# A change to a kernel

A Trainium2 kernel in Tile. Each change is traced through the code before it is run; then its result is given, and at the end why.

## The inputs

From the reference program:

~~~python
kernel_name = 'mk_sandwich_d2_jaxref_r8_67a172'
~~~

The reference program's inputs, by name, type and shape:

~~~text
L0_attn_x: float32 [16, 256, 128]
L0_attn_wq: float32 [128, 128]
L0_attn_wkv: float32 [256, 128]
L0_attn_wo: float32 [128, 128]
L0_attn_gamma: float32 [128]
L0_attn_beta: float32 [128]
L0_ffn_in_proj_w: float32 [384, 128]
L0_ffn_in_proj_b: float32 [384]
L0_ffn_out_w: float32 [128, 128]
L0_ffn_out_b: float32 [128]
L0_ffn_ln1_g: float32 [128]
L0_ffn_ln1_b: float32 [128]
L0_ffn_router_w: float32 [8, 128]
L0_ffn_router_b: float32 [8]
L0_ffn_w1: float32 [8, 128, 128]
L0_ffn_b1: float32 [8, 128]
L0_ffn_w2: float32 [8, 128, 128]
L0_ffn_b2: float32 [8, 128]
L0_ffn_ln2_g: float32 [128]
L0_ffn_ln2_b: float32 [128]
L1_attn_ln_g: float32 [128]
L1_attn_ln_b: float32 [128]
L1_attn_W_in: float32 [128, 256]
L1_attn_conv_w: float32 [128, 1, 4]
L1_attn_conv_b: float32 [128]
L1_attn_dt_w: float32 [128, 128]
L1_attn_dt_b: float32 [128]
L1_attn_B_w: float32 [128, 16]
L1_attn_C_w: float32 [128, 16]
L1_attn_log_A: float32 [128]
L1_attn_D_param: float32 [128]
L1_attn_W_out: float32 [128, 128]
L1_ffn_w1_w: float32 [512, 128]
L1_ffn_w1_s: float32 [512]
L1_ffn_w2_w: float32 [512, 128]
L1_ffn_w2_s: float32 [512]
L1_ffn_h1_w: float32 [512, 512]
L1_ffn_h1_s: float32 [512]
L1_ffn_h2_w: float32 [512, 512]
L1_ffn_h2_s: float32 [512]
L1_ffn_w3_w: float32 [128, 512]
L1_ffn_w3_s: float32 [128]
~~~

## The kernel

This version passes the check below. Parts that the changes do not touch are left out, as marked.

~~~python
import math
from contextlib import ExitStack, contextmanager
import concourse.bass as bass
import concourse.tile as tile
from concourse import mybir
from concourse.masks import make_identity
from concourse._compat import with_exitstack
F32 = mybir.dt.float32
F32R = mybir.dt.float32r
I32 = mybir.dt.int32
BF16 = mybir.dt.bfloat16
AF = mybir.ActivationFunctionType
ALU = mybir.AluOpType
AX = mybir.AxisListType
PSUM = bass.MemoryType.PSUM
P = 128
NS = 16
NH = 16
HD = 8
WIN = 16
NE = 8
DS = 16
KC = 4
G = 4
NG = NS // G
GN = G * P
EPS = 1e-5
BIG = 1e30
BK = 32
def bc(ap, dims):
    return bass.AP(ap.tensor, ap.offset, [list(ap.ap[0])] + [list(d) for d in dims])
@with_exitstack
def sandwich_kernel(ctx: ExitStack, tc: tile.TileContext, I: dict, out: bass.AP):
    nc = tc.nc
    V, S, PL, PE = nc.vector, nc.scalar, nc.gpsimd, nc.tensor
    x = I["x"]
    const = ctx.enter_context(tc.tile_pool(name="const", bufs=1))
    w_pool = [None]
    small = ctx.enter_context(tc.tile_pool(name="small", bufs=4))
    ps_mm = ctx.enter_context(tc.tile_pool(name="ps_mm", bufs=5, space=PSUM))
    ps_sc = ctx.enter_context(tc.tile_pool(name="ps_sc", bufs=2, space=PSUM))
    ps_x = ctx.enter_context(tc.tile_pool(name="ps_x", bufs=1, space=PSUM))
    def mm_tile():
        return ps_mm.tile([P, GN], F32, tag="mm", name="mm")
    def sc_tile():
        return ps_sc.tile([P, GN], F32, tag="sc", name="sc")
    @contextmanager
    def later():
        tc.trace_state.cur_priority += 10**6
        yield
        tc.trace_state.cur_priority -= 10**6
    X = const.tile([P, 2, NS, P], F32, name="X")
# ... lines 53 to 57 left out
    ident = const.tile([P, P], F32, name="ident")
    make_identity(nc, ident)
    mhalf = const.tile([P, NS], F32, name="mhalf")
    PL.memset(mhalf, -0.5)
    def load(name, shape=None, src=None, q=None, pool=None):
        pool = pool or w_pool[0]
        src = I[name] if src is None else src
        t = pool.tile(list(shape or src.shape), F32, name="c_" + name)
        (q or nc.sync).dma_start(out=t, in_=src)
        return t
    def load_row(name):
        n = I[name].shape[0]
        return load(name, [P, n], I[name].partition_broadcast(P))
    def load_col(name):
        return load(name, [P, 1], I[name].rearrange("(p o) -> p o", o=1))
    def pool(name, bufs=1, side="left", space=None):
        kw = {} if space is None else {"space": space}
        return tc.tile_pool(name=name, bufs=bufs, side=side, reuse_waits="tile", **kw)
    def weave(jobs, every=1, newest_first=False):
        jobs, active, t = list(jobs), [], 0
        while jobs or active:
            if jobs and t % every == 0:
                active.append(jobs.pop(0))
            for g in active[::-1] if newest_first else list(active):
                try:
                    next(g)
                except StopIteration:
                    active.remove(g)
            t += 1
            yield
    def merge(a, b, na, nb):
        for i in range(max(na, nb)):
            for g, n in ((a, na), (b, nb)):
                for _ in range((i + 1) * n // max(na, nb) - i * n // max(na, nb)):
                    next(g, None)
    def timeline(jobs):
        done, t = set(), 0
        while jobs:
            for job in list(jobs):
                name, first, before, g = job
                if t >= first and done.issuperset(before) and next(g, 0) == 0:
                    jobs.remove(job)
                    done.add(name)
            t += 1
            yield
    def run(g):
        for _ in g:
            pass
    def keep(v, base, ch, pattern):
        PL.affine_select(
            out=v, in_=v, compare_op=ALU.is_ge, fill=0.0, base=base, pattern=pattern, channel_multiplier=ch
        )
    def row(t, n=G):
        return bc(t, [[0, n], [1, P]])
    def moments(st, n, rs=None):
        m, var, t, r = (small.tile([P, n], F32, tag=f"{x}{n}", name=f"{x}{n}") for x in ("mom", "var", "tmp", "rs"))
        rs = r if rs is None else rs
        V.tensor_tensor(t, st[:, :, 1], st[:, :, 4], ALU.subtract)
        V.scalar_tensor_tensor(t, t, 0.25, t, ALU.mult, ALU.mult)
        V.tensor_tensor(var, st[:, :, 2], st[:, :, 5], ALU.add)
        V.scalar_tensor_tensor(var, var, 1.0 / P, t, ALU.mult, ALU.add)
        V.tensor_tensor(m, st[:, :, 1], st[:, :, 4], ALU.add)
        V.tensor_scalar(m, m, 0.5, None, ALU.mult)
        PL.tensor_scalar(rs, var, 1.0, EPS, ALU.mult, ALU.add)
        PL.tensor_tensor(rs, rs, mhalf[:, :n], ALU.pow)
        return m, var, rs
    def stats(src):
        n = len(src)
        st = small.tile([P, n, 6], F32, tag=f"st{n}", name="st")
# ... lines 127 to 130 left out
        mv = small.tile([P, n, 2], F32, tag=f"mv{n}", name="mv")
        for i in range(n):
            V.bn_aggr(mv[:, i, :], st[:, i, :])
        rs = small.tile([P, n], F32, tag=f"rs{n}", name="rs")
# ... lines 135 to 137 left out
    def apply_norm(dst, src, m, k, on_act=False):
        n = len(src)
        if on_act:
            nm = small.tile([P, n], F32, tag=f"nm{n}", name="nm")
            V.scalar_tensor_tensor(nm, m, -1.0, k, ALU.mult, ALU.mult)
        for i in range(n):
            if on_act:
                S.activation(dst[:, i, :], src[i], AF.Identity, bias=nm[:, i : i + 1], scale=k[:, i : i + 1])
            else:
                V.tensor_scalar(dst[:, i, :], src[i], m[:, i : i + 1], k[:, i : i + 1], ALU.subtract, ALU.mult)
    def blocks(t):
        return [t[:, i, :] for i in range(t.shape[1])]
    def norm(dst, src, on_act=False):
        m, _, rs = stats(blocks(src))
        apply_norm(dst, blocks(src), m, rs, on_act)
    def affine(t, g_row, b_row):
        PL.tensor_tensor(t, t, row(g_row), ALU.mult)
        PL.tensor_tensor(t, t, row(b_row), ALU.add)
    def transposed(src):
        ps = mm_tile()
        for i in range(G):
            PE.transpose(ps[:, i * P : (i + 1) * P], src[:, i, :], ident)
        return ps
    def g_tile(pool, tag, **kw):
        return pool.tile([P, G, P], F32, tag=tag, name=tag, **kw)
    def flat(t):
        return t.rearrange("p g d -> p (g d)")
    def residual(c, g, y, src=None):
        xs = X[:, c, g * G : (g + 1) * G, :]
        norm(y, y if src is None else src, on_act=True)
        PL.tensor_tensor(xs, xs, y, ALU.add)
    def block_mask(pool, size):
        t = pool.tile([P, P // size], F32, name="of_block")
        PL.memset(t, 1.0)
        keep(t, 0, 1, [[-size, P // size]])
        keep(t, size - 1, -1, [[size, P // size]])
        return t
    def head_mask(pool):
        heads = pool.tile([P, 2, 8], F32, name="heads")
        PL.memset(heads, 1.0)
        keep(heads, 0, 1, [[-64, 2], [-HD, 8]])
        keep(heads, HD - 1, -1, [[64, 2], [HD, 8]])
        t = pool.tile([P, 8], F32, name="of_head")
        V.tensor_reduce(t, heads.rearrange("p r h -> p h r"), AX.X, ALU.max)
        return t
    def block_ident(pool):
        one = pool.tile([P, BK], F32, name="id32")
        V.tensor_reduce(one, ident.rearrange("p (r i) -> p i r", i=BK), AX.X, ALU.max)
        four = pool.tile([P, 4, BK], BF16, name="id4")
        V.tensor_copy(four, bc(one, [[0, 4], [1, BK]]))
        return one, four
# ... lines 189 to 194 left out
    QW = BK + WIN
    QS = P + WIN
# ... lines 197 to 201 left out
    early = wa.tile([P, 1], F32, name="early")
    V.tensor_reduce(early, id32[:, 0:WIN], AX.X, ALU.max)
    oow_f = wa.tile([P, 4, QW], F32, name="oow_f")
# ... lines 205 to 209 left out
    oow1 = wa.tile([P, QW], F32, name="oow1")
    V.tensor_reduce(oow1, oow_f.rearrange("p r q -> p q r"), AX.X, ALU.max)
    oow = wa.tile([P, QW], BF16, name="oow")
    V.tensor_scalar(oow, oow1, 1.0, BIG, ALU.subtract, ALU.mult)
    carry = wa.tile([P, NS // 2, 4, 2, HD], F32, name="carry")
# ... lines 215 to 217 left out
        ps = sc_tile()[:, : 8 * QW].rearrange("p (h q) -> p h q", q=QW)
# ... lines 219 to 238 left out
    def messages(ps, tau, ve, s, h):
        for r in range(4):
            o = (s * NH + 4 * r + h) * QW
            PE.matmul(
                ps[r * BK : (r + 1) * BK, :, h, s, :],
                lhsT=ve[:, s, 4 * r + h].rearrange("p j d -> p (j d)"),
                rhs=tau[:, o : o + 2 * BK].rearrange("p (b q) -> p b q", q=BK),
                start=True,
                stop=True,
                tile_position=(0, r * BK),
                skip_group_check=True,
            )
    def gather(ps, msgT, c, pair):
        m1 = ad.tile([P, 2, 4, 8, HD], F32, tag="m1", name="m1", bufs=2)
        V.transpose(m1.rearrange("p b h j d -> p (b h j d)"), ps.rearrange("p b h s q -> p (b h s q)"))
        if c == 0:
            PL.tensor_copy(carry[:, pair], m1[:, 1, :, 3::4, :])
        else:
            first = m1[:, 0, :, 0::4, :]
            V.scalar_tensor_tensor(first, carry[:, pair], early, first, ALU.mult, ALU.add)
        for s in range(0, 8, 4):
            own = m1[:, 0, :, s + 1 : s + 4, :]
            V.scalar_tensor_tensor(own, m1[:, 1, :, s : s + 3, :], early, own, ALU.mult, ALU.add)
        V.transpose(msgT.rearrange("p s t -> p (s t)"), m1[:, 0].rearrange("p h j d -> p j h d"))
    def front(c, g, u):
        n0 = g * G
# ... lines 265 to 271 left out
        xn = ag.tile([P, G, P], F32, tag="xn", name="xn", bufs=3)
        apply_norm(xn, xin, m, rs)
        ps = transposed(xn)
        xT = g_tile(ag, "xT")
        S.copy(flat(xT), ps)
        q = ag.tile([P, G, QS], F32, tag="q", name="q")
        if c == 0:
            xa = ag.tile([WIN, G, P], F32, tag="xa", name="xa", bufs=1)
# ... lines 280 to 287 left out
            xaT = ag.tile([P, G * WIN], F32, tag="xaT", name="xaT")
# ... lines 289 to 292 left out
        ps = mm_tile()
        PE.matmul(ps, lhsT=wqT, rhs=flat(xT), start=True, stop=True)
# ... lines 295 to 299 left out
        ps = mm_tile()
        PE.matmul(ps, lhsT=wkT, rhs=flat(xT), start=True, stop=True)
# ... lines 302 to 307 left out
        for i in range(2):
            qe = ad.tile([P, 8, 2, QS], F32, tag="qe", name="qe")
# ... lines 310 to 317 left out
            ve = ad.tile([P, 2, NH, 4, HD], F32, tag="ve", name="ve")
# ... lines 319 to 328 left out
    def tail(c, g, u):
        ps = mm_tile()
        for j in range(G):
            PE.matmul(ps[:, j * P : (j + 1) * P], lhsT=u["msgT"][:, j, :], rhs=woT, start=True, stop=True)
        y = ag.tile([P, G, P], F32, tag="y", name="y")
        V.tensor_tensor(flat(y), ps, flat(u["xn"]), ALU.add)
        m, _, rs = stats(blocks(y))
        yield
        apply_norm(y, blocks(y), m, rs)
        affine(y, gamma, beta)
        yield
        m, _, rs = stats(blocks(y))
        yield
        apply_norm(y, blocks(y), m, rs, on_act=True)
        xs = X[:, c, g * G : (g + 1) * G, :]
        PL.tensor_tensor(xs, xs, y, ALU.add)
        yield
    HALF_DONE = 2 * (2 * NG + 1) + 4
    def window_attention():
        index = [(c, g) for c in range(2) for g in range(NG)]
        units = [{} for _ in index]
        fronts = [front(*i, u) for i, u in zip(index, units)]
        tails = []
        def advance():
            for t in list(tails):
                if next(t, 0) == 0:
                    tails.remove(t)
        for j in (0, 0, 1, 0):
            next(fronts[j])
        before = None
        for n in range(2 * len(units) + 1):
            i = n // 2
            for j in (i + 1, i + 2) if n % 2 else (i + 1,):
                if j < len(units):
                    next(fronts[j])
            now = None
            if n < 2 * len(units):
                now = units[i]["pairs"][n % 2] + (ad.tile([P, 2 * NH * QW + WIN], F32, tag="tau", name="tau"),)
                PL.memset(now[4][:, 2 * NH * QW :], 0.0)
            if before:
                pm = mm_tile().rearrange("p (b h s q) -> p b h s q", b=2, h=4, s=2)
            for s in range(2):
                for r in range(2):
                    if now:
                        scores(now[0], now[1], now[4], s, r)
                    if before:
                        for h in (2 * r, 2 * r + 1):
                            messages(pm, before[4], before[2], s, h)
                if s == 0:
                    advance()
                    yield
            if before:
                c, g = index[(n - 1) // 2]
                gather(pm, before[3], c, 2 * g + (n - 1) % 2)
            before = now
            advance()
            if n > 0 and n % 2 == 0:
                tails.append(tail(*index[i - 1], units[i - 1]))
            yield
        yield from weave(tails)
    sb = ExitStack()
    wb = sb.enter_context(pool("wb", 1, "right"))
    sh = ExitStack()
    bh0 = sh.enter_context(pool("bh0", 1, "right"))
    a_pool = [None]
    with later():
# ... lines 395 to 398 left out
        bv = wb.tile([P, P], F32, name="bv")
        V.tensor_copy(bv, bc(in_b[:, 2:3], [[0, P]]))
        ps = mm_tile()
        PE.matmul(ps[:, :P], lhsT=bv, rhs=outT, start=True, stop=True)
        V.tensor_tensor(x_b, x_b, ps[:, :P], ALU.add)
        same_block = wb.tile([P, 4, HD], F32, name="same_block")
        V.tensor_copy(same_block, bc(of_block, [[1, 4], [0, HD]]))
        half_of = wb.tile([P, 2], F32, name="half_of")
        V.tensor_reduce(half_of, id32.rearrange("p (a b) -> p a b", b=NS), AX.X, ALU.max)
        elsewhere = wb.tile([P, 2, NS], BF16, name="elsewhere")
        V.tensor_scalar(elsewhere, bc(half_of, [[1, 2], [0, NS]]), 1.0, BIG, ALU.subtract, ALU.mult)
    xb_h, xT_h = [], []
    def cross_tiles(pool):
        xb_h.append(pool.tile([P, NS, P], F32, name="xb"))
        xT_h.append(pool.tile([P, P, NS], F32, name="xTh"))
    cross_tiles(bh0)
    def cross_front(c, g):
        n0 = g * G
        xin = [X[:, c, n0 + i, :] for i in range(G)]
        m, _, rs = stats(xin)
        yield
        xb = xb_h[c][:, n0 : n0 + G, :]
        apply_norm(xb, xin, m, rs)
        ps = transposed(xb)
        S.copy(xT_h[c][:, :, n0 : n0 + G].rearrange("p t n -> p n t"), ps.rearrange("p (n t) -> p n t", t=P))
        PL.tensor_tensor(xb, xb, row(x_b), ALU.add)
        yield
    def cross_project(n):
        c, i = divmod(n, 4)
        xT = xT_h[c][:, i * BK : (i + 1) * BK, :].rearrange("p t n -> p (t n)")
        q, kT = (a_pool[0].tile([P, GN], F32, tag=t, name=t) for t in ("q", "kT"))
        for k, t in enumerate((q, kT)):
            ps = mm_tile()
            PE.matmul(ps, lhsT=inT[:, k * P : (k + 1) * P], rhs=xT, start=True, stop=True)
            S.activation(t, ps, AF.Identity, bias=in_b[:, k : k + 1])
        pv = mm_tile()
        for k in range(G):
            PE.matmul(
                pv[:, k * P : (k + 1) * P], lhsT=xT[:, k * P : (k + 1) * P], rhs=inT[:, 2 * P :], start=True, stop=True
            )
        return [
            {"out": xT_h[c][:, i * BK + 16 * t : i * BK + 16 * t + 16, :], "q": q, "kT": kT, "pv": pv, "t": t}
            for t in range(2)
        ]
    def cross_keys(u):
        ke = u["ke"] = a_pool[0].tile([P, 8, 2 * P], F32, tag="ke", name="ke")
        w = u["kT"][:, u["t"] * 2 * P : (u["t"] + 1) * 2 * P]
        for h in range(8):
            o, b = ke[:, h, :], of_head[:, h : h + 1]
            if h < 3:
                V.tensor_scalar(o, w, b, None, ALU.mult)
            elif h < 6:
                S.activation(o, w, AF.Copy, scale=b)
            else:
                PL.tensor_scalar(o, w, b, 1.0, ALU.mult, ALU.mult)
    def cross_blocks(u):
        ve = u["ve"] = a_pool[0].tile([P, 2, NH, 4, HD], F32, tag="ve", name="ve")
        for k in range(2):
            V.tensor_tensor(
                ve[:, k],
                bc(u["pv"][:, (2 * u["t"] + k) * P :], [[HD, NH], [0, 4], [1, HD]]),
                bc(of_block, [[0, NH], [1, 4], [0, HD]]),
                ALU.mult,
            )
    def cross_scores(u, r):
        if r == 0:
            u["at"] = a_pool[0].tile([P, 2, 2, 8, BK], F32, tag="at", name="at")
            u["ex"] = []
        rows = slice(r * 64, (r + 1) * 64)
        ps = sc_tile().rearrange("p (i h k) -> p i h k", i=2, k=BK)
        PE.matmul(
            ps.rearrange("p i h k -> p (i h) k"),
            lhsT=id4.rearrange("p j i -> p (j i)"),
            rhs=bc(elsewhere, [[0, 16], [1, BK]]),
            start=True,
            stop=False,
            skip_group_check=True,
        )
        for i in range(2):
            for j in range(4):
                t0 = i * P + j * BK
                PE.matmul(
                    ps[j * BK : (j + 1) * BK, i],
                    lhsT=u["q"][rows, u["t"] * 2 * P + t0 : u["t"] * 2 * P + t0 + BK],
                    rhs=u["ke"][rows, :, t0 : t0 + BK],
                    start=False,
                    stop=True,
                    tile_position=(r * 64, j * BK),
                    skip_group_check=True,
                )
        pk = ps.rearrange("p i h k -> p (i h) k")
        mx = small.tile([P, 16], F32, tag="mx", name="mx")
        V.tensor_reduce(mx, pk, AX.X, ALU.max)
        ex = a_pool[0].tile([P, 16, BK], F32, tag="ex", name="ex")
        V.tensor_tensor(ex, pk, bc(mx, [[1, 16], [0, BK]]), ALU.subtract)
        S.activation(flat(ex), flat(ex), AF.Exp, scale=qk_scale)
        u["ex"].append(ex)
    def cross_turn(u, r):
        V.transpose(u["at"][:, r].rearrange("p i h q -> p (i h q)"), flat(u["ex"][r]))
    def cross_values(u):
        at, ve = u["at"], u["ve"]
        ps = mm_tile()
        for i in range(2):
            for h in range(4):
                for r in range(4):
                    o = (2 * h + i) * BK
                    PE.matmul(
                        ps[r * BK : (r + 1) * BK, o : o + BK],
                        lhsT=ve[:, i, 4 * r + h].rearrange("p j d -> p (j d)"),
                        rhs=at[:, r // 2, i, 4 * (r % 2) + h, :],
                        start=True,
                        stop=True,
                        tile_position=(0, r * BK),
                        skip_group_check=True,
                    )
        for r in range(4):
            PE.matmul(
                ps[r * BK : (r + 1) * BK, 256:512].rearrange("p (h i q) -> p i h q", i=2, q=BK),
                lhsT=same_block.rearrange("p j d -> p (j d)"),
                rhs=at[:, r // 2, :, 4 * (r % 2) : 4 * (r % 2) + 4, :],
                start=True,
                stop=True,
                tile_position=(0, r * BK),
                skip_group_check=True,
            )
        t1 = a_pool[0].tile([P, 2, 4, 8, HD], F32, tag="t1", name="t1")
        V.transpose(t1.rearrange("p a h j d -> p (a h j d)"), ps)
        rc = small.tile([P, 32], F32, tag="rc", name="rc")
        V.reciprocal(rc, bc(t1[:, 1], [[HD, 32]]))
        cn = u["cn"] = a_pool[0].tile([P, 4, 8, HD], F32, tag="cn", name="cn")
        PL.tensor_tensor(
            cn.rearrange("p h j d -> p (h j) d"),
            t1[:, 0].rearrange("p h j d -> p (h j) d"),
            bc(rc, [[1, 32], [0, HD]]),
            ALU.mult,
        )
    def cross_out(u):
        V.transpose(u["out"].rearrange("p t n -> p (t n)"), u["cn"].rearrange("p h j d -> p j h d"))
    CROSS_HALF = 2 * 8 + 3
    def cross_attention():
        u = cross_project(0)
        cross_keys(u[0])
        cross_blocks(u[0])
        for n in range(16 + 2):
            if n < 16:
                cross_scores(u[n], 0)
            if 0 < n < 17:
                cross_turn(u[n - 1], 1)
            if n + 1 < 16:
                if n % 2:
                    u += cross_project(n // 2 + 1)
                cross_keys(u[n + 1])
            if n > 1:
                cross_out(u[n - 2])
            yield
            if n < 16:
                cross_scores(u[n], 1)
                cross_turn(u[n], 0)
            if n + 1 < 16:
                cross_blocks(u[n + 1])
            if 0 < n < 17:
                cross_values(u[n - 1])
            yield
    def experts(c, g):
        n0 = g * G
        ps = mm_tile()
        for i in range(G):
            PE.matmul(ps[:, i * P : (i + 1) * P], lhsT=xT_h[c][:, :, n0 + i], rhs=outT, start=True, stop=True)
        h = bm.tile([P, G, P], F32, tag="h", name="h")
# ... lines 568 to 572 left out
        ps = transposed(h)
        hT = bm.tile([P, GN], F32, tag="hT", name="hT")
        S.activation(hT, ps, AF.Identity, bias=ln1_b, scale=ln1_g)
        yield
        ps = mm_tile()
# ... lines 578 to 581 left out
        pb, q, gt, sel, cnt = (
            small.tile([P, G, NE], F32, tag="r_" + n, name="r_" + n, bufs=2) for n in ("pb", "q", "gt", "sel", "cnt")
        )
        v = small.tile([P, G, 8], F32, tag="r_v", name="r_v", bufs=2)
        r1 = small.tile([P, G], F32, tag="r1", name="r1")
        of_e = [[1, G], [0, NE]]
        V.tensor_tensor(pb, ps[:, : G * NE].rearrange("p (i e) -> p i e", e=NE), bc(rout_b, [[0, G], [1, NE]]), ALU.add)
        V.tensor_reduce(r1, pb, AX.X, ALU.max)
        V.tensor_tensor(pb, pb, bc(r1, of_e), ALU.subtract)
        S.activation(flat(pb), flat(pb), AF.Exp)
        V.tensor_reduce(r1, pb, AX.X, ALU.add)
        V.reciprocal(r1, r1)
        V.tensor_tensor(pb, pb, bc(r1, of_e), ALU.mult)
        for i in range(G):
            V.max(v[:, i, :], pb[:, i, :])
        second = bc(v[:, 0, 1:2], [[8, G], [0, NE]])
        V.tensor_tensor(gt, pb, second, ALU.is_gt)
# ... lines 599 to 605 left out
        mask = small.tile([P, G, 2, NE], F32, tag="mask", name="mask", bufs=2)
# ... lines 607 to 610 left out
        ps = mm_tile()
        for i in range(G):
            PE.transpose(ps[: 2 * NE, i * P : (i + 1) * P], mask[:, i].rearrange("p k e -> p (k e)"), ident)
        mT = bm.tile([2 * NE, GN], F32R, tag="mT", name="mT")
        S.copy(mT, ps[: 2 * NE, :])
        off = bm.tile([NE, GN], BF16, tag="off", name="off")
        V.tensor_scalar(off, ps[:NE, :], 1.0, BIG, ALU.subtract, ALU.mult)
        yield
        acc = ps_x.tile([P, GN], F32, tag="acc", name="acc")
        PE.matmul(acc, lhsT=b2p, rhs=mT, start=True, stop=False)
        for e in range(NE + 1):
            if e < NE:
# ... lines 623 to 625 left out
                he = bm.tile([P, GN], F32, tag="he", name="he", bufs=3)
# ... lines 627 to 634 left out
        ps = mm_tile()
        for i in range(G):
            PE.transpose(ps[:, i * P : (i + 1) * P], hT[:, i * P : (i + 1) * P], ident)
        y = bm.tile([P, G, P], F32, tag="h", name="y")
# ... lines 639 to 646 left out
        apply_norm(y, blocks(y), m, rs, on_act=True)
        xs = X[:, c, n0 : n0 + G, :]
        PL.tensor_tensor(xs, xs, y, ALU.add)
        yield
    def chain(*gs):
        for g in gs:
            yield from g
    sx = ExitStack()
    a_pool[0] = sx.enter_context(pool("ba", 2, "right"))
    window = window_attention()
    for _ in range(HALF_DONE):
        next(window)
    cross = chain(weave([cross_front(0, g) for g in range(NG)]), cross_attention())
    merge(window, cross, 17, 14)
    run(window)
    sa.close()
    w1 = ctx.enter_context(pool("w1"))
    with pool("w1_tmp") as w1_tmp, later():
        w_pool[0] = w1
        ln_g, ln_b = load_col("ln_g"), load_col("ln_b")
        W_in = load("W_in")
        conv_w = load("conv_w")
        conv_b, D_col = load_col("conv_b"), load_col("D")
        dt_b = load_row("dt_b")
        dtB_w = w1.tile([P, P + DS], F32, name="dtB_w")
# ... lines 672 to 674 left out
        W_out = load("W_out")
        s1, s2, sh1, sh2 = (load(n) for n in ("s1", "s2", "sh1", "sh2"))
        s3 = load_col("s3")
        negA = load_row("log_A")
        S.activation(negA, negA, AF.Exp)
        V.tensor_scalar(negA, negA, -1.0, None, ALU.mult)
        TS = 16
        HALF = (8, 4, 2, 1)
        min_f = w1_tmp.tile([P, 4, P], F32, name="min_f")
        mout_f = w1_tmp.tile([P, 4 * 64 + P], F32, name="mout_f")
        mg = w1.tile([P, 4, 64], F32, name="mg")
# ... lines 686 to 706 left out
        same = w1.tile([P, 8], F32, name="same")
# ... lines 708 to 710 left out
        m_in = w1.tile([P, 4, P], F32R, name="m_in")
        m_out = w1.tile([P, 4 * 64 + P], F32R, name="m_out")
        m_same = w1.tile([P, 8, TS], F32R, name="m_same")
# ... lines 714 to 716 left out
        C_rep = w1.tile([P, 8, DS], F32, name="C_rep")
# ... lines 718 to 730 left out
    b2 = wm.tile([2 * NE, P], F32, name="b2")
    for i in range(2):
        nc.gpsimd.dma_start(out=b2[i * NE : (i + 1) * NE, :], in_=I["b2"])
    b2p = wm.tile([2 * NE, P], F32R, name="b2p")
    b2l = wm.tile([2 * NE, P], F32, name="b2l")
    is_hi = wm.tile([2 * NE, 2], F32, name="is_hi")
# ... lines 737 to 743 left out
    of_expert = wm.tile([NE, NE, P], BF16, name="of_expert")
    V.tensor_copy(of_expert, bc(ident[0:NE, 0:NE], [[1, NE], [0, P]]))
    after_first = wm.tile([P, G, NE], F32, name="after_first")
    PL.memset(after_first, 1.0)
    PL.memset(after_first[:, :, 0:1], 0.0)
    cross_tiles(bh1)
    merge(weave([cross_front(1, g) for g in range(NG)]), cross, 6, 6 + 14 - 14)
    for _ in range(CROSS_HALF - 14):
        next(cross)
    first = [(("E", i // NG, i % NG), 5 * i, (), experts(i // NG, i % NG)) for i in range(2 * NG)]
    rounds = timeline(first)
    merge(cross, rounds, 17, 20)
    run(cross)
    sx.close()
    sh.close()
    with (
        pool("b2", 2, "right") as b2,
        pool("bg", 2, "right") as bg,
        pool("bd", 1, "right") as bd,
    ):
        x_tail = b2.tile([P, NS, KC - 1], F32, name="x_tail", bufs=1)
        states = b2.tile([P, 2, P], F32, name="states", bufs=1)
        rs_h = [b2.tile([P, NS], F32, name=f"rs_h{c}", bufs=1) for c in range(2)]
        xs_q, sz_q = {}, {}
        PL.memset(x_tail, 0.0)
        def ssm_in(c, g):
            n0 = g * G
            if g % 2 == 0:
                for of, t in ((xs_q, "xs"), (sz_q, "sz")):
                    of[c, g // 2] = b2.tile([P, 8, P], F32, tag=t, name=t)
            xin = [X[:, c, n0 + i, :] for i in range(G)]
            m, var, rs = stats(xin)
            V.tensor_copy(rs_h[c][:, n0 : n0 + G], rs)
            k = small.tile([P, G], F32, tag="k4", name="k4")
            V.tensor_tensor(k, rs, rs, ALU.mult)
            V.tensor_tensor(k, k, var, ALU.mult)
            PL.tensor_scalar(k, k, 1.0, EPS, ALU.mult, ALU.add)
            PL.tensor_tensor(k, k, mhalf[:, :G], ALU.pow)
            V.tensor_tensor(k, k, rs, ALU.mult)
            yield
            xl = bg.tile([P, G, P], F32, tag="xl", name="xl", bufs=1)
            apply_norm(xl, xin, m, k)
            yield
            ps = transposed(xl)
            xT = g_tile(bg, "xT")
            S.activation(flat(xT), ps, AF.Identity, bias=ln_b, scale=ln_g)
            yield
            xp = bg.tile([P, G, KC - 1 + P], F32, tag="xp", name="xp")
            ps = mm_tile()
            PE.matmul(ps, lhsT=W_in[:, 0:P], rhs=flat(xT), start=True, stop=True)
            PL.tensor_copy(xp[:, :, 0 : KC - 1], x_tail[:, n0 : n0 + G, :])
            S.copy(xp[:, :, KC - 1 :], ps.rearrange("p (g t) -> p g t", t=P))
            if c == 0:
                PL.tensor_copy(x_tail[:, n0 : n0 + G, :], xp[:, :, P : P + KC - 1])
            ps = mm_tile()
            PE.matmul(ps, lhsT=W_in[:, P : 2 * P], rhs=flat(xT), start=True, stop=True)
            S.activation(flat(sz_q[c, g // 2][:, n0 % 8 : n0 % 8 + G, :]), ps, AF.Silu)
            cv = g_tile(bg, "cv")
            V.tensor_scalar(cv, xp[:, :, 0:P], conv_w[:, 0:1], conv_b, ALU.mult, ALU.add)
            for k_ in range(1, KC):
                V.scalar_tensor_tensor(cv, xp[:, :, k_ : k_ + P], conv_w[:, k_ : k_ + 1], cv, ALU.mult, ALU.add)
            S.activation(
                xs_q[c, g // 2][:, :, (g % 2) * 64 : (g % 2) * 64 + 64].rearrange("p k (n t) -> p n k t", t=TS),
                cv.rearrange("p n (k t) -> p n k t", t=TS),
                AF.Silu,
            )
            yield
        def ssm_quad(c, quad, q):
            sz = sz_q[c, q][:, :, quad * 64 : quad * 64 + 64]
            xs = xs_q[c, q][:, quad * 4 : quad * 4 + 4, :]
            xs_k = flat(xs)
            pd = [sc_tile() for _ in range(2)]
            v = bd.tile([P, 2, 2, P], F32, tag="sp_v", name="sp_v")
            for i in range(4):
                o = pd[i // 2][:, (i % 2) * 144 : (i % 2) * 144 + 144]
                PE.matmul(o, lhsT=xs[:, i, :], rhs=dtB_w, start=True, stop=True)
                if i % 2:
                    V.tensor_tensor(
                        v[:, i // 2], bc(pd[i // 2], [[144, 2], [1, P]]), bc(dt_b, [[0, 2], [1, P]]), ALU.add
                    )
            v = v.rearrange("p a b d -> p (a b d)")
            e, w = (bd.tile([P, GN], F32, tag=t, name=t) for t in ("sp_e", "sp_w"))
            S.activation(e, v, AF.Abs)
            S.activation(e, e, AF.Exp, scale=-1.0)
            Bm = bd.tile([P, 4, 8, DS], F32, tag="Bm", name="Bm")
            for i in range(2):
                V.tensor_tensor(
                    Bm[:, 2 * i : 2 * i + 2, :, :],
                    bc(pd[i][:, P:], [[144, 2], [0, 8], [1, DS]]),
                    bc(same, [[0, 2], [1, 8], [0, DS]]),
                    ALU.mult,
                )
            ps = mm_tile()
            PE.matmul(ps[0:DS, :], lhsT=B_w, rhs=xs_k, start=True, stop=True)
            BT = bd.tile([DS, 4, P], F32, tag="BT", name="BT")
            S.copy(flat(BT), ps[0:DS, :])
            ps = mm_tile()
            PE.matmul(ps, lhsT=C_rep, rhs=xs_k, start=True, stop=True)
            CT = bd.tile([DS, 4, P], F32, tag="CT", name="CT")
            S.copy(flat(CT), ps[0:DS, :])
            Cm = bd.tile([P, 4, P], F32, tag="Cm", name="Cm")
            V.tensor_tensor(
                Cm.rearrange("p k (n t) -> p k n t", t=TS),
                ps.rearrange("p (k n t) -> p k n t", n=8, t=TS),
                bc(same, [[0, 4], [1, 8], [0, TS]]),
                ALU.mult,
            )
            yield
            V.tensor_scalar(w, e, 1.0, None, ALU.add)
            V.scalar_tensor_tensor(e, w, 1.0, e, ALU.subtract, ALU.subtract)
            S.activation(w, w, AF.Ln)
            V.scalar_tensor_tensor(v, v, 0.0, e, ALU.max, ALU.subtract)
            PL.tensor_tensor(v, v, w, ALU.add)
            dtA = bd.tile([P, GN], F32, tag="dtA", name="dtA")
            V.scalar_tensor_tensor(
                dtA.rearrange("p (k d) -> p k d", d=P), v.rearrange("p (k d) -> p k d", d=P), 0.0, row(negA),
                ALU.max, ALU.mult,
            )
            ah, al = (bd.tile([P, GN], F32R, tag=t, name=t) for t in ("ah", "al"))
            S.copy(ah, dtA)
            V.tensor_tensor(al, dtA, ah.bitcast(F32), ALU.subtract)
            yield
# ... lines 866 to 868 left out
            u = bd.tile([P, 4, P], F32, tag="u", name="u")
# ... lines 870 to 873 left out
            Gm = bd.tile([P, 4, 4 * 64 + P], F32, tag="Gm", name="Gm")
# ... lines 875 to 882 left out
            V.tensor_tensor(
                Gm[:, :, 256:], ps.rearrange("p (k t) -> p k t", t=P), bc(ident, [[0, 4], [1, P]]), ALU.mult
            )
            yield
            vs = [None] * 4
            for i in (3, 0, 1, 2):
                ps = mm_tile()
                PE.matmul(ps, lhsT=m_in[:, i, :], rhs=ah, start=True, stop=False)
                PE.matmul(ps, lhsT=m_in[:, i, :], rhs=al, start=False, stop=True)
                t = vs[i] = bd.tile([P, 4, P], F32, tag=f"v{i}", name=f"v{i}")
                S.activation(flat(t), ps, AF.Exp)
                PL.tensor_tensor(t, t, u, ALU.mult)
            ps = mm_tile()
            PE.matmul(ps, lhsT=flat(m_same), rhs=ah, start=True, stop=False)
            PE.matmul(ps, lhsT=flat(m_same), rhs=al, start=False, stop=True)
            dec = bd.tile([P, 4, P], F32, tag="dec", name="dec")
            S.activation(flat(dec), ps, AF.Exp)
            yield
            ps = mm_tile()
# ... lines 902 to 909 left out
            Hs = bd.tile([P, 4, P], F32, tag="H", name="H")
            first = c == 0 and quad == 0
            H = [None if first else states[:, q, :]] + [Hs[:, i, :] for i in range(4)]
# ... lines 913 to 918 left out
            pr = bd.tile([P, 4, 4 * 64 + P], F32, tag="pr", name="pr")
            y = bd.tile([P, 4, P], F32, tag="y", name="y")
            for i in range(4):
                ps = mm_tile()
                cols = slice(i * P, (i + 1) * P)
                PE.matmul(ps[:, :384], lhsT=ah[:, cols], rhs=m_out, start=True, stop=False)
                PE.matmul(ps[:, :384], lhsT=al[:, cols], rhs=m_out, start=False, stop=True)
                E = bd.tile([P, 384], F32, tag="E", name="E", bufs=2)
                S.activation(E, ps[:, :384], AF.Exp)
                ps = mm_tile()
# ... lines 929 to 934 left out
                PE.matmul(ps[:, 384:512], lhsT=u[:, i, :], rhs=Gm[:, i, 256:384], start=True, stop=True)
                n_pr = 256
                if H[i] is not None:
                    PE.matmul(ps[:, 256:384], lhsT=H[i], rhs=Cm[:, i, :], start=True, stop=True)
                    n_pr = 384
                V.tensor_tensor(pr[:, i, :n_pr], ps[:, :n_pr], E[:, :n_pr], ALU.mult)
                V.scalar_tensor_tensor(y[:, i, :], xs[:, i, :], D_col, ps[:, 384:512], ALU.mult, ALU.add)
                if H[i] is None:
                    PL.memset(pr[:, i, 256:384], 0.0)
            V.tensor_copy(states[:, q, :], H[4])
            PL.tensor_tensor(y, y, pr[:, :, 256:], ALU.add)
# ... lines 946 to 957 left out
        def ssm_out(c, g):
            n0 = g * G
            ps = mm_tile()
            for j in range(G):
                PE.matmul(ps[:, j * P : (j + 1) * P], lhsT=sz_q[c, g // 2][:, n0 % 8 + j, :], rhs=W_out, start=True, stop=True)
            y = g_tile(bg, "y")
            for j in range(G):
                V.scalar_tensor_tensor(
                    y[:, j, :], X[:, c, n0 + j, :], rs_h[c][:, n0 + j : n0 + j + 1], ps[:, j * P : (j + 1) * P],
                    ALU.mult, ALU.add,
                )
            m, _, rs = stats(blocks(y))
            yield
            apply_norm(y, blocks(y), m, rs, on_act=True)
            xs = X[:, c, n0 : n0 + G, :]
            PL.tensor_tensor(xs, xs, y, ALU.add)
            yield
        TW = {"tw1T": (1, 4 * P), "tw2T": (1, 4 * P), "th1T": (4, 4 * P), "th2T": (4, 4 * P), "tw3T": (4, P)}
        def tern_src(n):
            return I[n].rearrange("(k p) o -> p k o", p=P)
        twr = {n: tw_pool.tile([P, k, o], F32R, name="r_" + n) for n, (k, o) in TW.items()}
        rest = const.tile([P, sum(k for k, _ in TW.values())], F32, name="rest")
        wide_bits = const.tile([1, 1], I32, name="wide_bits")
        n_rest = [0]
        def ternary():
            for i, (n, (k, o)) in enumerate(TW.items()):
                for j in range(k):
                    r, w = twr[n][:, j, :], raw_pool.tile([P, 4 * P], F32, tag="raw", name="raw")[:, :o]
# ... lines 986 to 997 left out
        def half(c, t):
            q4 = [("Q", c, q, i) for q in range(2) for i in range(2)]
            jobs = []
            for g in range(NG):
                before = [("E", c, g)] if c == 0 else [("O", 0, g // 2 * 2 + i) for i in range(2)]
                jobs.append((("I", c, g), t, before, ssm_in(c, g)))
            for n, (_, _, q, i) in enumerate(q4):
                before = [("I", c, 2 * q), ("I", c, 2 * q + 1)] + q4[n - 1 : n]
                jobs.append((q4[n], t, before, ssm_quad(c, i, q)))
            for g in range(NG):
                jobs.append((("O", c, g), t, [("Q", c, g // 2, 1)], ssm_out(c, g)))
            return jobs
        first += half(0, 20) + [("T", 22, (), ternary())]
        run(rounds)
# ... lines 1012 to 1014 left out
        def ffn(c, g, exact):
            n0, d1 = g * G, dp[0]
            W = weights[exact]
# ... lines 1018 to 1024 left out
            if exact:
                xh, xl = (d1.tile([P, GN], F32R, tag=t, name=t) for t in ("xh", "xl"))
# ... lines 1027 to 1034 left out
            def product(ps, w, o, parts):
                n = len(parts) * len(parts[0])
                i = 0
                for k, xs in enumerate(parts):
                    for xp in xs:
                        PE.matmul(ps, lhsT=w[:, k, o * P : (o + 1) * P], rhs=xp, start=(i == 0), stop=(i == n - 1))
                        i += 1
            def layer(tag, bufs, unit, parts):
                if exact:
                    hi, lo = (d1.tile([P, 4, GN], F32R, tag=tag + t, name=tag + t, bufs=bufs) for t in "hl")
                    for o in range(4):
                        f = d1.tile([P, GN], F32, tag="f", name="f", bufs=2)
# ... lines 1047 to 1055 left out
                f = d1.tile([P, 4, GN], F32, tag=tag + "h", name=tag, bufs=bufs)
# ... lines 1057 to 1060 left out
            def gate(o, f, parts):
                pa, pb = mm_tile(), mm_tile()
                product(pa, W["tw1T"], o, parts)
                product(pb, W["tw2T"], o, parts)
                a = d1.tile([P, GN], F32, tag="a", name="a")
                S.activation(a, pa, AF.Silu, scale=s1[:, o : o + 1])
                V.scalar_tensor_tensor(f, pb, s2[:, o : o + 1], a, ALU.mult, ALU.mult)
            def hidden(wn, sc):
                def unit(o, f, parts):
                    ps = mm_tile()
                    product(ps, W[wn], o, parts)
                    S.activation(f, ps, AF.Gelu, scale=sc[:, o : o + 1])
                return unit
# ... lines 1074 to 1094 left out
        def last(exact):
            fs = [
                (("F", c, g), 8 * (c * NG + g), [("O", 1, g)] * c, ffn(c, g, exact)) for c in range(2) for g in range(NG)
            ]
            run(timeline(fs[::-1] + [j[:2] + ([n for n in j[2] if n[1] == 1],) + j[3:] for j in half(1, 0)]))
# ... lines 1100 to 1160 left out
def kernel(**inputs):
# ... lines 1162 to 1165 left out
    for name, a in _arrays(inputs).items():
        arrays[f"in_{name}"] = a
        aps[name] = nc.dram_tensor(f"in_{name}", a.shape, mybir.dt.from_np(a.dtype), kind="ExternalInput").ap()
    out = nc.dram_tensor("out_0", (NS, 2 * P, P), F32, kind="ExternalOutput").ap()
# ... lines 1170 to 1174 left out
~~~

## The check

Each version is built for the chip and then run in the instruction-level simulator with its race detector on. The run must end, and the outputs must be finite and agree with the reference within bounds. A version can fail by a data race, a semaphore race, a deadlock, NaN or inf, wrong values, a read of memory that it has not written, or a refusal by the build. The simulator fills memory that was never written with NaN and refuses most reads of bytes that still belong to an earlier tile. Tile gives a tile its slot at its first write; tiles of one tag take their slots in the order in which the code first writes them, while other ready work may be reordered; a deadlock over slots is found when the kernel is built.

## Change 1, to the kernel above

~~~diff
--- before.py
+++ after.py
@@ -59,6 +59,8 @@
     make_identity(nc, ident)
     mhalf = const.tile([P, NS], F32, name="mhalf")
     PL.memset(mhalf, -0.5)
+    e_base = const.tile([P, 1], F32, name="e_base")
+    PL.memset(e_base, math.e)
     def load(name, shape=None, src=None, q=None, pool=None):
         pool = pool or w_pool[0]
         src = I[name] if src is None else src
@@ -95,11 +97,16 @@
         while jobs:
             for job in list(jobs):
                 name, first, before, g = job
-                if t >= first and done.issuperset(before) and next(g, 0) == 0:
-                    jobs.remove(job)
-                    done.add(name)
+                if t >= first and done.issuperset(before):
+                    mark = next(g, 0)
+                    done.add(name if mark == 0 else mark)
+                    if mark == 0:
+                        jobs.remove(job)
             t += 1
             yield
+    def chain(*gs):
+        for g in gs:
+            yield from g
     def run(g):
         for _ in g:
             pass
@@ -343,7 +350,7 @@
         xs = X[:, c, g * G : (g + 1) * G, :]
         PL.tensor_tensor(xs, xs, y, ALU.add)
         yield
-    HALF_DONE = 2 * (2 * NG + 1) + 4
+    HALF_DONE = 2 * (2 * NG + 1) + 4 + 3
     def window_attention():
         index = [(c, g) for c in range(2) for g in range(NG)]
         units = [{} for _ in index]
@@ -383,7 +390,8 @@
             before = now
             advance()
             if n > 0 and n % 2 == 0:
-                tails.append(tail(*index[i - 1], units[i - 1]))
+                c, g = index[i - 1]
+                tails.append(chain(tail(c, g, units[i - 1]), cross_front(0, g) if c == 0 else ()))
             yield
         yield from weave(tails)
     sb = ExitStack()
@@ -419,6 +427,7 @@
         yield
         xb = xb_h[c][:, n0 : n0 + G, :]
         apply_norm(xb, xin, m, rs)
+        yield
         ps = transposed(xb)
         S.copy(xT_h[c][:, :, n0 : n0 + G].rearrange("p t n -> p n t"), ps.rearrange("p (n t) -> p n t", t=P))
         PL.tensor_tensor(xb, xb, row(x_b), ALU.add)
@@ -542,8 +551,7 @@
         for n in range(16 + 2):
             if n < 16:
                 cross_scores(u[n], 0)
-            if 0 < n < 17:
-                cross_turn(u[n - 1], 1)
+                cross_scores(u[n], 1)
             if n + 1 < 16:
                 if n % 2:
                     u += cross_project(n // 2 + 1)
@@ -551,13 +559,13 @@
             if n > 1:
                 cross_out(u[n - 2])
             yield
+            if 0 < n < 17:
+                cross_values(u[n - 1])
             if n < 16:
-                cross_scores(u[n], 1)
                 cross_turn(u[n], 0)
+                cross_turn(u[n], 1)
             if n + 1 < 16:
                 cross_blocks(u[n + 1])
-            if 0 < n < 17:
-                cross_values(u[n - 1])
             yield
     def experts(c, g):
         n0 = g * G
@@ -588,7 +596,7 @@
         V.tensor_tensor(pb, ps[:, : G * NE].rearrange("p (i e) -> p i e", e=NE), bc(rout_b, [[0, G], [1, NE]]), ALU.add)
         V.tensor_reduce(r1, pb, AX.X, ALU.max)
         V.tensor_tensor(pb, pb, bc(r1, of_e), ALU.subtract)
-        S.activation(flat(pb), flat(pb), AF.Exp)
+        PL.tensor_tensor(pb, bc(e_base, [[0, G], [0, NE]]), pb, ALU.pow)
         V.tensor_reduce(r1, pb, AX.X, ALU.add)
         V.reciprocal(r1, r1)
         V.tensor_tensor(pb, pb, bc(r1, of_e), ALU.mult)
@@ -648,16 +656,13 @@
         xs = X[:, c, n0 : n0 + G, :]
         PL.tensor_tensor(xs, xs, y, ALU.add)
         yield
-    def chain(*gs):
-        for g in gs:
-            yield from g
     sx = ExitStack()
     a_pool[0] = sx.enter_context(pool("ba", 2, "right"))
     window = window_attention()
     for _ in range(HALF_DONE):
         next(window)
-    cross = chain(weave([cross_front(0, g) for g in range(NG)]), cross_attention())
-    merge(window, cross, 17, 14)
+    cross = cross_attention()
+    merge(window, cross, 10, 10)
     run(window)
     sa.close()
     w1 = ctx.enter_context(pool("w1"))
@@ -674,6 +679,9 @@
         B_w, C_w = load("B_w"), load("C_w")
         W_out = load("W_out")
         s1, s2, sh1, sh2 = (load(n) for n in ("s1", "s2", "sh1", "sh2"))
+        for t in (W_in[:, P:], conv_w, conv_b, s1):
+            V.tensor_scalar(t, t, 0.5, None, ALU.mult)
+        V.tensor_tensor(s2, s2, s1, ALU.mult)
         s3 = load_col("s3")
         negA = load_row("log_A")
         S.activation(negA, negA, AF.Exp)
@@ -747,7 +755,7 @@
     PL.memset(after_first, 1.0)
     PL.memset(after_first[:, :, 0:1], 0.0)
     cross_tiles(bh1)
-    merge(weave([cross_front(1, g) for g in range(NG)]), cross, 6, 6 + 14 - 14)
+    merge(weave([cross_front(1, g) for g in range(NG)]), cross, 7, 4)
     for _ in range(CROSS_HALF - 14):
         next(cross)
     first = [(("E", i // NG, i % NG), 5 * i, (), experts(i // NG, i % NG)) for i in range(2 * NG)]
@@ -758,7 +766,7 @@
     sh.close()
     with (
         pool("b2", 2, "right") as b2,
-        pool("bg", 2, "right") as bg,
+        pool("bg", 1, "right") as bg,
         pool("bd", 1, "right") as bd,
     ):
         x_tail = b2.tile([P, NS, KC - 1], F32, name="x_tail", bufs=1)
@@ -797,16 +805,26 @@
                 PL.tensor_copy(x_tail[:, n0 : n0 + G, :], xp[:, :, P : P + KC - 1])
             ps = mm_tile()
             PE.matmul(ps, lhsT=W_in[:, P : 2 * P], rhs=flat(xT), start=True, stop=True)
-            S.activation(flat(sz_q[c, g // 2][:, n0 % 8 : n0 % 8 + G, :]), ps, AF.Silu)
+            th = bg.tile([P, GN], F32, tag="th", name="th")
+            S.activation(th, ps, AF.Tanh)
+            V.scalar_tensor_tensor(flat(sz_q[c, g // 2][:, n0 % 8 : n0 % 8 + G, :]), th, 1.0, ps, ALU.add, ALU.mult)
             cv = g_tile(bg, "cv")
             V.tensor_scalar(cv, xp[:, :, 0:P], conv_w[:, 0:1], conv_b, ALU.mult, ALU.add)
             for k_ in range(1, KC):
                 V.scalar_tensor_tensor(cv, xp[:, :, k_ : k_ + P], conv_w[:, k_ : k_ + 1], cv, ALU.mult, ALU.add)
-            S.activation(
-                xs_q[c, g // 2][:, :, (g % 2) * 64 : (g % 2) * 64 + 64].rearrange("p k (n t) -> p n k t", t=TS),
-                cv.rearrange("p n (k t) -> p n k t", t=TS),
-                AF.Silu,
-            )
+            yield
+            th = bg.tile([P, GN], F32, tag="th", name="th")
+            S.activation(th, flat(cv), AF.Tanh)
+            for j in range(G):
+                o = (g % 2 * G + j) * TS
+                V.scalar_tensor_tensor(
+                    xs_q[c, g // 2][:, :, o : o + TS],
+                    th[:, j * P : (j + 1) * P].rearrange("p (k t) -> p k t", t=TS),
+                    1.0,
+                    cv[:, j, :].rearrange("p (k t) -> p k t", t=TS),
+                    ALU.add,
+                    ALU.mult,
+                )
             yield
         def ssm_quad(c, quad, q):
             sz = sz_q[c, q][:, :, quad * 64 : quad * 64 + 64]
@@ -822,10 +840,7 @@
                         v[:, i // 2], bc(pd[i // 2], [[144, 2], [1, P]]), bc(dt_b, [[0, 2], [1, P]]), ALU.add
                     )
             v = v.rearrange("p a b d -> p (a b d)")
-            e, w = (bd.tile([P, GN], F32, tag=t, name=t) for t in ("sp_e", "sp_w"))
-            S.activation(e, v, AF.Abs)
-            S.activation(e, e, AF.Exp, scale=-1.0)
-            Bm = bd.tile([P, 4, 8, DS], F32, tag="Bm", name="Bm")
+            Bm = bd.tile([P, 4, 8, DS], F32, tag="Bm", name="Bm", bufs=2)
             for i in range(2):
                 V.tensor_tensor(
                     Bm[:, 2 * i : 2 * i + 2, :, :],
@@ -841,7 +856,7 @@
             PE.matmul(ps, lhsT=C_rep, rhs=xs_k, start=True, stop=True)
             CT = bd.tile([DS, 4, P], F32, tag="CT", name="CT")
             S.copy(flat(CT), ps[0:DS, :])
-            Cm = bd.tile([P, 4, P], F32, tag="Cm", name="Cm")
+            Cm = bd.tile([P, 4, P], F32, tag="Cm", name="Cm", bufs=2)
             V.tensor_tensor(
                 Cm.rearrange("p k (n t) -> p k n t", t=TS),
                 ps.rearrange("p (k n t) -> p k n t", n=8, t=TS),
@@ -849,20 +864,22 @@
                 ALU.mult,
             )
             yield
+            e, w, ln = (bd.tile([P, GN], F32, tag=t, name=t) for t in ("sp_e", "sp_w", "sp_ln"))
+            S.activation(e, v, AF.Abs)
+            S.activation(e, e, AF.Exp, scale=-1.0)
+            S.activation(ln, e, AF.Ln, bias=1.0)
             V.tensor_scalar(w, e, 1.0, None, ALU.add)
             V.scalar_tensor_tensor(e, w, 1.0, e, ALU.subtract, ALU.subtract)
-            S.activation(w, w, AF.Ln)
             V.scalar_tensor_tensor(v, v, 0.0, e, ALU.max, ALU.subtract)
-            PL.tensor_tensor(v, v, w, ALU.add)
-            dtA = bd.tile([P, GN], F32, tag="dtA", name="dtA")
+            V.tensor_tensor(v, v, ln, ALU.add)
             V.scalar_tensor_tensor(
-                dtA.rearrange("p (k d) -> p k d", d=P), v.rearrange("p (k d) -> p k d", d=P), 0.0, row(negA),
+                w.rearrange("p (k d) -> p k d", d=P), v.rearrange("p (k d) -> p k d", d=P), 0.0, row(negA),
                 ALU.max, ALU.mult,
             )
             ah, al = (bd.tile([P, GN], F32R, tag=t, name=t) for t in ("ah", "al"))
-            S.copy(ah, dtA)
-            V.tensor_tensor(al, dtA, ah.bitcast(F32), ALU.subtract)
-            yield
+            V.tensor_copy(ah, w)
+            V.tensor_tensor(al, w, ah.bitcast(F32), ALU.subtract)
+            yield ("Q2", c, q, quad)
             ps = mm_tile()
             for i in range(4):
                 PE.transpose(ps[:, i * P : (i + 1) * P], xs[:, i, :], ident)
@@ -897,6 +914,13 @@
             PE.matmul(ps, lhsT=flat(m_same), rhs=al, start=False, stop=True)
             dec = bd.tile([P, 4, P], F32, tag="dec", name="dec")
             S.activation(flat(dec), ps, AF.Exp)
+            E = bd.tile([P, 4, 384], F32, tag="E", name="E")
+            for i in range(4):
+                ps = mm_tile()
+                cols = slice(i * P, (i + 1) * P)
+                PE.matmul(ps[:, :384], lhsT=ah[:, cols], rhs=m_out, start=True, stop=False)
+                PE.matmul(ps[:, :384], lhsT=al[:, cols], rhs=m_out, start=False, stop=True)
+                S.activation(E[:, i, :], ps[:, :384], AF.Exp)
             yield
             ps = mm_tile()
             for i in range(4):
@@ -920,12 +944,6 @@
             y = bd.tile([P, 4, P], F32, tag="y", name="y")
             for i in range(4):
                 ps = mm_tile()
-                cols = slice(i * P, (i + 1) * P)
-                PE.matmul(ps[:, :384], lhsT=ah[:, cols], rhs=m_out, start=True, stop=False)
-                PE.matmul(ps[:, :384], lhsT=al[:, cols], rhs=m_out, start=False, stop=True)
-                E = bd.tile([P, 384], F32, tag="E", name="E", bufs=2)
-                S.activation(E, ps[:, :384], AF.Exp)
-                ps = mm_tile()
                 for j in range(3):
                     PE.matmul(
                         ps[:, 64 * j : 64 * j + 64], lhsT=vs[j][:, i, :], rhs=Gm[:, i, 64 * j : 64 * j + 64],
@@ -937,7 +955,7 @@
                 if H[i] is not None:
                     PE.matmul(ps[:, 256:384], lhsT=H[i], rhs=Cm[:, i, :], start=True, stop=True)
                     n_pr = 384
-                V.tensor_tensor(pr[:, i, :n_pr], ps[:, :n_pr], E[:, :n_pr], ALU.mult)
+                V.tensor_tensor(pr[:, i, :n_pr], ps[:, :n_pr], E[:, i, :n_pr], ALU.mult)
                 V.scalar_tensor_tensor(y[:, i, :], xs[:, i, :], D_col, ps[:, 384:512], ALU.mult, ALU.add)
                 if H[i] is None:
                     PL.memset(pr[:, i, 256:384], 0.0)
@@ -957,6 +975,7 @@
             yield
         def ssm_out(c, g):
             n0 = g * G
+            yield
             ps = mm_tile()
             for j in range(G):
                 PE.matmul(ps[:, j * P : (j + 1) * P], lhsT=sz_q[c, g // 2][:, n0 % 8 + j, :], rhs=W_out, start=True, stop=True)
@@ -1002,7 +1021,7 @@
                 before = [("E", c, g)] if c == 0 else [("O", 0, g // 2 * 2 + i) for i in range(2)]
                 jobs.append((("I", c, g), t, before, ssm_in(c, g)))
             for n, (_, _, q, i) in enumerate(q4):
-                before = [("I", c, 2 * q), ("I", c, 2 * q + 1)] + q4[n - 1 : n]
+                before = [("I", c, 2 * q), ("I", c, 2 * q + 1)] + [("Q2",) + q4[n - 1][1:]] * (n > 0)
                 jobs.append((q4[n], t, before, ssm_quad(c, i, q)))
             for g in range(NG):
                 jobs.append((("O", c, g), t, [("Q", c, g // 2, 1)], ssm_out(c, g)))
@@ -1063,7 +1082,8 @@
                 product(pa, W["tw1T"], o, parts)
                 product(pb, W["tw2T"], o, parts)
                 a = d1.tile([P, GN], F32, tag="a", name="a")
-                S.activation(a, pa, AF.Silu, scale=s1[:, o : o + 1])
+                S.activation(a, pa, AF.Tanh, scale=s1[:, o : o + 1])
+                V.scalar_tensor_tensor(a, a, 1.0, pa, ALU.add, ALU.mult)
                 V.scalar_tensor_tensor(f, pb, s2[:, o : o + 1], a, ALU.mult, ALU.mult)
             def hidden(wn, sc):
                 def unit(o, f, parts):
~~~

### Trace

1. The diff in order.
   - `e_base`: new [128,1] const, Pool memset.
   - `timeline`: a yielded value goes into `done`; `chain` moves up.
   - `HALF_DONE`: 22 to 25. `cross_front(0, g)` is chained onto window tails and gains a yield. `cross` loses its weave; merge counts change.
   - `cross_attention`: both score halves come first, then values, then both turns (tags `ex`, `at`, `sc`).
   - `experts`: Exp becomes a Pool pow.
   - `W_in[:, P:]`, `conv_w`, `conv_b`, `s1` are halved; `s2` is multiplied by `s1`.
   - `bg`: bufs 2 to 1. `ssm_in`: Silu becomes Tanh, new tag `th`, one more yield.
   - `ssm_quad`: `Bm`, `Cm` get bufs=2; `sp_ln` is new; `dtA` becomes `w`; stage 1 yields `("Q2", c, q, quad)`; `E` is one [128,4,384] tile made a stage earlier.
   - `ssm_out`: leading yield. `half`: a quad waits on its predecessor's Q2 instead of its end.
   - `gate`: Silu becomes Tanh.

2. Arithmetic. silu(z) = (z/2)(1 + tanh(z/2)). With halved `W_in[:, P:]`, ps holds z/2 and `(th + 1) * ps` is right. The halved conv gives the same form. In `gate`, `s2` becomes s2·s1/2, and `(a+1)*pa*s2*pb` equals silu(s1·pa)·s2·pb. The multiply of `s2` follows the halving of `s1` in code, so the dependency is correct. Each new Vector op reads at most one PSUM tensor, as the Trainium skill's PSUM page requires. Values hold here.

3. Softplus: `ln = Ln(1*e + 1.0)` reads `e` before `V.scalar_tensor_tensor(e, w, 1.0, e, ...)` overwrites it, and that write is ordered behind it. The correction term is unchanged. `w` is rewritten as dtA after its last use. Pool pow takes SBUF operands only; pb is at most 0, so e^pb is finite.

4. Is `xT_h[0]` complete when `cross_project(0)` reads it? The tail for unit 3 is appended at n=8, after that trip's last advance. Advances then come before yields 19, 20, 21, 22, 23, 24, 25: seven calls. Tail has four yields; call 5 finishes it and runs front segment 1, calls 6 and 7 run segments 2 and 3. Segment 3 holds `PL.tensor_tensor(xb, xb, row(x_b), ...)`. With HALF_DONE=25 everything is written.

5. Cross counts: 10 + 4 + (19−14) = 19 = CROSS_HALF, and 36−19 = 17 fits `merge(cross, rounds, 17, 20)`. `cross_values(u[n-1])` runs after both turns of n−1, and `cross_out(u[n-2])` after its values. The pair of `sc` tiles drains into two `ex` tiles. No unwritten read appears.

6. Does `bg` with one slot lock up when four `ssm_in` jobs run in step? All four transposes write `mm`; three hold until `xT` frees. Slots four and five serve x0 and z0, so `xT(g0)` is released. `th` goes z0, z1, z2, z3, then c0; the z tiles need no `cv`. x2 and x3 may hold two slots on `xp`, but z3 still gets one. Then c0 frees `cv(g0)`, then `xp`. It drains.

7. How far do quads overlap now? In `last`, `half(1, 0)` has first=0 and keeps only names with n[1]==1, so all four `I` jobs run together and end on one tick, say T. Quads A, B, C, D follow in list order. A runs stage 0 at T and stage 1 at T+1, yielding Q2. B is later in the same list pass, so B stage 0 is also at T+1. Likewise C stage 0 at T+2 and D stage 0 at T+3. Keys match: `("Q2", c, q, quad)` against `("Q2",) + (c, q, i)`. All four quads are open at once, not two.

8. Code order of `mm` first writes (5 slots), stages numbered from 0, naming B_w tiles b and C_rep tiles c:
   - T: bA, cA.
   - T+1: bB, cB.
   - T+2: A stage 2 (transpose tA, Gm product gA), then bC, cC.
   - T+3: A stage 3 (vs, dec, E: 9 tiles), B stage 2 (tB, gB), then bD, cD.
   - T+4: A stage 4: its first `ps = mm_tile()`.
   Part of `ssm_quad` is left out; an extra hidden yield in stage 2 or later would only push A's last stages later.

9. Which of these still hold a slot before A stage 4?
   - cC: `Cm` has 2 slots, so `Cm(C)` needs `Cm(A)` released. `Cm(A)` is read by `rhs=Cm[:, i, :]` in A's final loop. Held.
   - tB: `u` has one slot; `u(A)` is read by `lhsT=u[:, i, :]` in A's final loop. That the hidden lines fill `u` from the transpose follows from shape and placement. Held.
   - gB: `Gm` has one slot; `V.tensor_tensor(Gm[:, :, 256:], ps...` reads this ps, and `Gm(A)` is read by `rhs=Gm[:, i, 256:384]` in A's final loop. Held.
   - bD: `S.copy(flat(BT), ...)` needs `BT(C)`'s slot, and `BT(C)` is consumed in C stage 2, whose mm tiles come after A stage 4. Held.
   - cD: `CT(D)` needs `CT(C)` for the same reason. Held.
   bC drains: B stage 2 writes gB, releasing `BT(B)` and `CT(B)`.

10. That is cC, tB, gB, bD, cD: five of five. A stage 4 needs the next `mm` slot, yet only A's final loop releases `Cm(A)`, `u(A)` and `Gm(A)`. Could A's tile jump ahead? Tiles of one tag are first written in code order, so bD and cD must come first. Could D's matmuls wait for `pd`? That would still leave A's tile behind them. FFN jobs in the same timeline use `mm` too, which only adds pressure.

11. Does the first half meet it earlier? There `I(0,2)` and `I(0,3)` wait on later experts, so the quads probably come as pairs with a gap. A pair holds fewer tiles and may drain. The second half has no such gap.

12. Space: `bg` halves; `bd` adds Bm, Cm, `sp_ln` (2 KiB each) and 3 KiB for `E`, minus 2 KiB for `dtA`. Growth is small, and the total cannot be formed.

13. Weighing: arithmetic, first writes and counts hold. Q2 chaining opens four quads over single-slot `u`, `Gm`, `BT`, `CT` and two-slot `Cm`, filling five `mm` slots with tiles that wait on A's unissued last stages. The forecast is a slot cycle found at build; the hidden lines on `u` and `BT` are the main uncertainty.

Verdict before the run: it deadlocks (chance of passing: 17 in 100).

### Result

The version deadlocked.

~~~text
DeadlockException: Deadlock detected!
Tile sc_7055 (needed by I-7058, InstMatmult from kernel.py::837) is waiting for a slot of tag 'sc' (without tag= or offset=, a tile's tag is its name) of pool 'ps_sc' (bufs=2); all of that tag's slots are held by sc_6928, sc_6929.
Tile sp_v_6930 (needed by I-6933, InstTensorTensor from kernel.py::839) is waiting for a slot of tag 'sp_v' (without tag= or offset=, a tile's tag is its name) of pool 'bd' (bufs=1); all of that tag's slots are held by sp_v_6860.
Tile u_7027 (needed by I-7028, InstTensorTensor from kernel.py::887) is waiting for a slot of tag 'u' (without tag= or offset=, a tile's tag is its name) of pool 'bd' (bufs=1); all of that tag's slots are held by u_6900.
Tile Gm_7034 (needed by I-7035, InstTensorTensor from kernel.py::894) is waiting for a slot of tag 'Gm' (without tag= or offset=, a tile's tag is its name) of pool 'bd' (bufs=1); all of that tag's slots are held by Gm_6907.
Tile BT_7069 (needed by I-7070, InstTensorCopy from kernel.py::854) is waiting for a slot of tag 'BT' (without tag= or offset=, a tile's tag is its name) of pool 'bd' (bufs=1); all of that tag's slots are held by BT_6942.
Tile Cm_6948 (needed by I-6949, InstTensorTensor from kernel.py::860) is waiting for a slot of tag 'Cm' (without tag= or offset=, a tile's tag is its name) of pool 'bd' (bufs=2); all of that tag's slots are held by Cm_6828, Cm_6878.
Tile mm_7083 (needed by I-7084, InstMatmult from kernel.py::1059) is waiting for a slot of tag 'mm' (without tag= or offset=, a tile's tag is its name) of pool 'ps_mm' (bufs=5); all of that tag's slots are held by mm_6944, mm_7022, mm_7029, mm_7067, mm_7071.
Tile CT_7073 (needed by I-7074, InstTensorCopy from kernel.py::858) is waiting for a slot of tag 'CT' (without tag= or offset=, a tile's tag is its name) of pool 'bd' (bufs=1); all of that tag's slots are held by CT_6946.
If the tiles on a line above must be live at the same time, raise bufs= for their tag or give some of them another tag.
[cut]
~~~

## Trying a fix

Steps 7 to 10 found it: `mm_6944` is cC, stuck on `Cm_6948`; `mm_7022` and `mm_7029` are tB and gB, stuck on `u_7027` and `Gm_7034`; `mm_7067` and `mm_7071` are bD and cD. A repair must keep quads C and D closed while A is open.

~~~diff
--- before.py
+++ after.py
@@ -1023,4 +1023,5 @@
             for n, (_, _, q, i) in enumerate(q4):
                 before = [("I", c, 2 * q), ("I", c, 2 * q + 1)] + [("Q2",) + q4[n - 1][1:]] * (n > 0)
+                before += q4[: max(n - 1, 0)]
                 jobs.append((q4[n], t, before, ssm_quad(c, i, q)))
             for g in range(NG):
~~~

A quad now needs its predecessor's Q2 and the end of every quad before that one, so at most two are open. While A waits for its last stage, only B's two tiles for `u` and `Gm` stay in `mm`, leaving three slots. No bytes are added. The risks are a hidden yield inside A's last stage, which would let B's nine tiles in first, and `ffn` tiles in the remaining slots. Chance of passing: 77 in 100.

The patched version passed the check.

The run confirms that the patch cures the fault for the check; the patched version was not run on a chip. It keeps the early start behind Q2 but gives up the overlap of a quad with any quad before its immediate predecessor. "A repair must keep quads C and D closed while A is open" is too strong: more slots for `u`, `Gm` and `Cm` are another, untested place.

## Why change 1 failed

A tile whose reader waits for another slot keeps its own. Once all slots of a tag are held in this way, the tag's next tile waits, and no later tile of the tag can pass it, because tiles of one tag are first written in code order. A ring is closed when the slots waited for are freed only by stages whose own tiles come later in that order. Here those include A's last stage, whose `mm` tiles stand behind mm_7083.

Before the change, `q4[n - 1 : n]` made each quad wait for its predecessor's end, so the single slots of `u` and `Gm` were never asked for by a second quad ahead of the first quad's last loop.

On a chip. The build stops while the instructions are being ordered, so no program exists and nothing reaches a chip.

The trace in hindsight. The forecast was right. Steps 7 and 9 decided it and hold: the Q2 chaining overlaps the quads, and the readers of five `mm` tiles wait on `Cm`, `u`, `Gm`, `BT` and `CT`.

Step 10 is false in "A stage 4 needs the next `mm` slot": the next waiting tile is mm_7083. The marked line numbers and the hunk headers put its line, 1059 of the failing version, at the `PE.matmul` in the FFN's `product`. Step 10 allowed for FFN tiles only as added pressure. Step 8 has the same fault: its code order leaves the FFN tiles out and names A stage 4 next, although the FFN jobs come first in the list that `last` runs.

Step 9 rested on left-out lines for how `u` is filled and when `BT` and `CT` are read; the message confirms that `u`, `BT` and `CT` wait. In the printed code FFN jobs run only in `last`, together with the second half, so the jam is there, as step 11 expected. Step 12 formed no space total; the patched version, which adds no tile, passed the build. Its "`bg` halves" is false: `xl` already had bufs=1 and `th` is new, so the printed `bg` tiles shrink only by about a third, from roughly 18 KiB to 12 KiB per partition.

To carry over. When a change lets a job start before its predecessor ends, list in code order the tiles of each shared tag that the newly overlapping stages and the other jobs beside them write first. Then check whether tiles whose readers wait on tags with too few slots can fill the shared tag before the stage that would free those slots has its own tiles.
